# A change to a kernel

A Trainium2 kernel in raw Bass. Each change is traced through the code before it is run; then its result is given, and at the end why.

## The inputs

The reference program's inputs, by name, type and shape:

~~~text
x: float32 [16, 128, 512]
ctx_512: float32 [16, 128, 128]
L0_xattn_q_norm_w: float32 [512]
L0_xattn_k_norm_w: float32 [128]
L0_xattn_w_out: float32 [512, 512]
L0_ffn_w_up_q: int32 [2048, 512]
L0_ffn_w_up_scale: float32 [2048, 8]
L0_ffn_b_up: float32 [2048]
L0_ffn_w_up_lora_a: float32 [512, 16]
L0_ffn_w_up_lora_b: float32 [16, 2048]
L0_ffn_w_down_q: int32 [512, 2048]
L0_ffn_w_down_scale: float32 [512, 32]
L0_ffn_b_down: float32 [512]
L0_ffn_w_down_lora_a: float32 [2048, 16]
L0_ffn_w_down_lora_b: float32 [16, 512]
~~~

## The kernel

This version passes the check below. Parts that the changes do not touch are left out, as marked.

~~~python
from contextlib import ExitStack
import concourse.bass as bass
import numpy as np
from concourse import mybir
F32 = mybir.dt.float32
F32R = mybir.dt.float32r
F16 = mybir.dt.float16
I32 = mybir.dt.int32
ALU = mybir.AluOpType
ACT = mybir.ActivationFunctionType
AXX = mybir.AxisListType.X
P = 128
EPS = 1e-5
SCALE_STEPS = 17
XN_SCALE = 1024.0
Q_TOP, K_TOP = 2.0 ** 10, 2.0 ** 11
# ... lines 17 to 39 stand in the diff
    B, T, C = x.shape
    CK = ctx.shape[2]
    HD, NG = 32, 4
    NN = C // HD // NG
    H = wuq.shape[0]
    R = wua.shape[1]
    KC, HC = C // P, H // P
    HG = 4
# ... lines 48 to 59 stand in the diff
        def sem(name):
            return es.enter_context(nc.semaphore(name))
        wu_hi, wu_lo = sb("wu_hi", [P, KC, H], F16), sb("wu_lo", [P, KC, H], F16)
        wd_hi, wd_lo = sb("wd_hi", [P, HC, C], F16), sb("wd_lo", [P, HC, C], F16)
        wo_hi, wo_lo = sb("wo_hi", [P, NN, C], F32R), sb("wo_lo", [P, NN, C], F32R)
# ... lines 65 to 69 left out
        x2_hi = x2[:, 0:1024].bitcast(F16).rearrange("p (h t) -> p h t", h=HC)
        x2_lo = x2[:, 1024:2048].bitcast(F16).rearrange("p (h t) -> p h t", h=HC)
# ... lines 72 to 81 left out
        qw_bc, kw_bc = high_area[:, 2368:2368 + C], high_area[:, 2880:2880 + CK]
        R3 = 3 * R
# ... lines 84 to 91 left out
        cw, sw = sb("cw", [P, C]), sb("sw", [P, C])
        cwk, swk = sb("cwk", [P, CK]), sb("swk", [P, CK])
        tabs = sb("tabs", [P, 2 * P + 2 * HD])
        ident, mask = tabs[:, 0:P], tabs[:, P:2 * P]
        cos_s, sin_s = tabs[:, 2 * P:2 * P + HD], tabs[:, 2 * P + HD:]
# ... lines 97 to 106 left out
        ident16, minus16 = sb("ident16", [P, P], F16), sb("minus16", [P, P], F16)
# ... lines 108 to 114 left out
        arg, inv = sb("arg", [P, 2, 2]), sb("inv", [P, 2, 2])
        arg2, inv2 = sb("arg2", [P, 2]), sb("inv2", [P, 2])
        minus_half = sb("minus_half", [P, 2])
        nmax = sb("nmax", [P, 2, NN * NG])
        rsum, rinv = sb("rsum", [P, 2, NN * NG]), sb("rinv", [P, 2, NN * NG])
        s_up, s_dn = sb("s_up", [P, HC, C // QB]), sb("s_dn", [P, KC, H // QB])
        b_up = sb("b_up", [P, HC])
# ... lines 122 to 124 left out
        kap = sb("kap", [P, 8])
        su, sd = sb("su", [P, 1]), sb("sd", [P, 1])
        wmax, wpow2, wsq = sb("wmax", [P, 2]), sb("wpow2", [P, 2]), sb("wsq", [P, 2])
        arg_mul, arg_add, score_scale = sb("arg_mul", [P, 2]), sb("arg_add", [P, 2]), sb("score_scale", [P, 1])
        def bank(name):
            return es.enter_context(nc.psum_tensor(name, [P, 512], F32))
# ... lines 131 to 137 stand in the diff
        wq_in = [sem(f"wq_in{i}") for i in range(4)]
        down_bias_in, b_flat_in = sem("down_bias_in"), sem("b_flat_in")
        x_in = [sem(f"x_in{i}") for i in range(RING)]
# ... lines 141 to 145 left out
        scale_steps, scales_ready = sem("scale_steps"), sem("scales_ready")
        tables_ready, pool_consts = sem("tables_ready"), sem("pool_consts")
        norm_scale_steps = sem("norm_scale_steps")
        bias_scaled = sem("bias_scaled")
        a_high, a_low, b_high, b_low = sem("a_high"), sem("a_low"), sem("b_high"), sem("b_low")
        ident_cast, minus_cast, b_turned = sem("ident_cast"), sem("minus_cast"), sem("b_turned")
# ... lines 152 to 155 left out
        w_turned, w_high, w_rest, w_low = sem("w_turned"), sem("w_high"), sem("w_rest"), sem("w_low")
        x_stats, x_moments, ctx_sq = sem("x_stats"), sem("x_moments"), sem("ctx_sq")
        norm_args, norms = sem("norm_args"), sem("norms")
# ... lines 159 to 168 left out
        xn2_ready, xn2_turned, xn_high, xn_low = sem("xn2_ready"), sem("xn2_turned"), sem("xn_high"), sem("xn_low")
        up_done, x2_high, x2_low = sem("up_done"), sem("x2_high"), sem("x2_low")
        ff_read, down_done, down_read, y_base = sem("ff_read"), sem("down_done"), sem("down_read"), sem("y_base")
# ... lines 172 to 174 left out
            v = v.rearrange("p (h s d) -> p h s d", s=2, d=HD // 2)
            return v[:, :, ::-1, :] if swap else v
        def scale_of(t):
# ... lines 178 to 213 stand in the diff
            def load_batch(n):
                c = n % RING
                if n >= RING:
                    sp.wait_ge(x1_ready, n - RING + 1)
                sp.dma_start(xt[:, c, :], x[n]).then_inc(x_in[c], 16)
                if n >= RING:
                    sp.wait_ge(heads_out, n - RING + 1)
                sp.dma_start(kvt[:, c, :], ctx[n]).then_inc(kv_in[c], 16)
            def load_group(g):
                if g >= 4:
                    sp.wait_ge(w_turned, 4 * (g - 3))
                src = wuq_v[g] if g < 4 else wdq_v[g - 4]
                sp.dma_start(stage_i[:, g % 4], src).then_inc(wq_in[g % 4], 16)
            def store(n):
# ... lines 228 to 245 stand in the diff
            load_batch(3)
            sp.dma_start(bd_bc[:], bd.rearrange("(a n) -> a n", a=1).broadcast_to([P, C])).then_inc(down_bias_in, 16)
            sp.wait_ge(parts_empty, 2)
            for s in range(SLOTS):
                n = at(s, R_KLOW)
                if n is not None:
                    sp.wait_ge(k_low, n + 1)
                    sp.wait_ge(k_high, n + 1)
                    if n > 0:
                        sp.wait_ge(scores, 4 * n)
                    sp.dma_start_transpose(kT[:], k3[:].rearrange("p g a d -> p (g a d)")).then_inc(k_turned, 16)
                n = at(s, R_QLOW)
# ... lines 258 to 275 left out
        def _(pool):
# ... lines 277 to 281 left out
            pool.memset(ones8[:], 1.0).then_inc(pool_consts, 1)
            def rotary_tables(*tables):
                for dst, w, tab, swap in tables:
                    n = w.shape[1] // HD
                    pool.tensor_tensor(halves(dst[:], False), halves(w, swap),
                                       tab.rearrange("p (s d) -> p s d", s=2).unsqueeze(1).broadcast_to([P, n, 2, HD // 2]),
                                       ALU.mult).then_inc(tables_ready, 1)
            def dequant(t):
                g, j = divmod(t, 4)
                v, vi = stage[:, g % 4, j, :], stage_i[:, g % 4, j, :]
                pool.wait_ge(wq_in[g % 4], 16 * (g // 4 + 1))
                pool.tensor_scalar(v, vi, -7.5, 1.0, ALU.add, ALU.mult).then_inc(deq_g1, 1)
                pool.wait_ge(deq_g1, t + 1 - len([u for u in DVE_TILES if u < t]))
# ... lines 295 to 300 stand in the diff
                kv = kvt[:, c, :]
                if n > 0:
                    pool.wait_ge(k_low, n)
                pool.tensor_tensor(k_cos[:], kv, cwk[:], ALU.mult).then_inc(k_parts, 1)
                pool.tensor_tensor(halves(k_sin[:], False), halves(kv, True), halves(swk[:], False),
# ... lines 306 to 316 stand in the diff
                    if n is not None:
                        p = n % 2
                        pool.wait_ge(inv_sums, 4 * n + m + 1)
                        pool.tensor_tensor(pr[:, m], pr[:, m],
                                           rinv[:, p, 4 * m:4 * m + 4].unsqueeze(2).broadcast_to([P, NG, P]),
                                           ALU.mult).then_inc(probs, 1)
            def cosines(s):
                n = at(s, R_COSINES)
                if n is not None:
                    pool.wait_ge(x_centred, n + 1)
                    if n > 0:
                        pool.wait_ge(q_ready, n)
                    pool.tensor_tensor(t_cos[:], xc[:], cw[:], ALU.mult).then_inc(q_cos, 1)
            def norm_and_residual(s):
                n = at(s, R_POW2)
                if n is not None:
                    p = n % 2
                    pool.wait_ge(arg2_ready, n + 1)
                    pool.tensor_tensor(inv2[:, p:p + 1], arg2[:, p:p + 1], minus_half[:, 0:1],
                                       ALU.pow).then_inc(norm2, 1)
                n = at(s, R_NORM2)
                if n is not None:
# ... lines 339 to 341 left out
                    pool.wait_ge(x1_ready, n + 1)
                    if n >= 2:
                        pool.wait_ge(y_out[p], 16 * (n // 2))
# ... lines 345 to 368 stand in the diff
                          wda.rearrange("(c p) r -> p c r", p=P)).then_inc(scales_in, 16)
            act.dma_start(b_nat[:], bu.rearrange("(c p) -> c p", p=P)).then_inc(scales_in, 16)
            def order_wout():
                act.wait_ge(wout_in, 16)
                for j in range(KC):
                    act.activation(wo_nat[:, j, :].rearrange("p (n g d) -> p n g d", g=NG, d=HD),
                                   wo_raw[:, j, :].rearrange("p (g n d) -> p n g d", g=NG, d=HD),
                                   ACT.Copy).then_inc(wo_ordered, 1)
# ... lines 377 to 392 stand in the diff
                    act.wait_ge(a_turned, i + 1)
                    act.activation(dst, ff[i % 2][0:R3, :].bitcast(F16)[:, 0:n], ACT.Copy).then_inc(a_copied, 1)
# ... lines 395 to 405 stand in the diff
                    act.wait_ge(q_ready, n + 1)
                    if n > 0:
                        act.wait_ge(q_turned, 16 * n)
                    act.activation(q3[:, :, 0:3:2, :], q[:].rearrange("p (h d) -> p h d", d=HD).unsqueeze(2)
                                   .broadcast_to([P, NN * NG, 2, HD]), ACT.Copy).then_inc(q_high, 1)
            def split_heads_out(s):
                n = at(s, R_OSPLIT)
                if n is not None:
                    act.wait_ge(heads_out, n + 1)
                    act.activation(oT_hi[:].rearrange("p n t -> p (n t)"), tb[1][:], ACT.Copy).then_inc(o_high, 1)
            def exponentials(s):
                for m in range(NN):
                    n = at(s, R_EXP[m])
                    if n is not None:
                        p = n % 2
                        act.wait_ge(row_max, 4 * n + m + 1)
                        for g in range(NG):
                            j = 4 * m + g
                            last = act.activation(pr[:, m, g, :], pr[:, m, g, :], ACT.Exp,
# ... lines 425 to 436 stand in the diff
                    if n > 0:
# ... lines 438 to 449 stand in the diff
                    act.activation(xnT_hi[:, n % 2], kxb[:].rearrange("p (k t) -> p k t", k=KC),
                                   ACT.Copy, scale=XN_SCALE).then_inc(xn_high, 1)
            def hidden_high(s):
# ... lines 453 to 485 stand in the diff
                return pe.matmul(dst, src, ident[0:src.shape[0], 0:src.shape[0]], is_transpose=True, **kw)
            def spread_tops():
                pe.wait_ge(tops_ready, 7)
                turn(sbk[1][0:8, 0:P], tops[:], start=True, stop=True).then_inc(tops_turned, 1)
                pe.wait_ge(pool_consts, 2)
                pe.wait_ge(diag8_ready, 1)
                pe.matmul(tb[0][:, 0:8], ones8[:], diag8[:], start=True, stop=True).then_inc(tops_spread, 1)
            def wout_turn(m):
# ... lines 494 to 498 left out
                for j in range(KC):
                    last = turn(tb[m % 2][:, P * j:P * j + P], wo_nat[:, j, P * m:P * m + P], start=True, stop=True)
                last.then_inc(wo_turned, 1)
            def lora_turn():
# ... lines 503 to 505 left out
                for i, chunks in enumerate((range(0, 4), range(4, 12), range(12, 20))):
                    if i == 2:
                        pe.wait_ge(a_copied, 1)
                    for j, b in enumerate(chunks):
                        last = pe.transpose(ff[i % 2][0:R3, 64 * j:64 * j + 64].bitcast(F16),
                                            a_parts[:, b].rearrange("p k r -> p (k r)"), ident16[:])
                    last.then_inc(a_turned, 1)
# ... lines 513 to 525 stand in the diff
                    a, b = a_dn3[:, P * (t - UP_TILES):P * (t - UP_TILES) + P], b_dn3[:]
                pe.matmul(bank[:], a, b, start=True, stop=False, skip_group_check=True)
                if j == 0:
                    by_dve = len([u for u in DVE_TILES if u < 4 * g + 4])
                    pe.wait_ge(deq_v, by_dve)
                    pe.wait_ge(deq_g, 4 * g + 4 - by_dve)
                for i in range(4):
                    last = turn(bank[:, P * i:P * i + P], stage[:, g % 4, i, P * j:P * j + P],
                                start=False, stop=(i == 3), skip_group_check=True)
                last.then_inc(w_turned, 1)
            def weights_rest(t):
                if t == 0:
# ... lines 538 to 544 stand in the diff
                    if n is not None:
                        pe.wait_ge(probs, 4 * n + m + 1)
                        if m >= 2:
                            pe.wait_ge(probsT, 4 * n + m - 1)
                        elif n == 0:
                            pe.wait_ge(wo_low, NN - 1 + m)
# ... lines 551 to 554 left out
                        for g in range(NG):
                            last = turn(tb[m % 2][:, P * g:P * g + P], pr[:, m, g, :], start=True, stop=True)
                        last.then_inc(probs_turned, 1)
# ... lines 558 to 565 stand in the diff
            def products(s):
                for m in range(NN):
                    n = at(s, R_SCORES[m])
                    if n is not None:
                        if m == 0:
                            pe.wait_ge(q_turned, 16 * n + 16)
                            pe.wait_ge(k_turned, 16 * n + 16)
                            if n == 0:
                                pe.wait_ge(bias_scaled, 1)
                        if 4 * n + m >= 2:
                            pe.wait_ge(masked, 4 * n + m - 1)
                        for g in range(NG):
                            last = pe.matmul(sbk[m % 2][:, P * g:P * g + P], qT[0:HD3, 4 * m + g, :], kT[0:HD3, g, :],
# ... lines 579 to 581 left out
                if n is not None:
                    pe.wait_ge(probsT, 4 * n + 4)
                    for g in range(NG):
                        d = slice(HD * g, HD * g + HD)
                        last = pe.matmul(tb[1][d, :], kvt[:, n % RING, d], prT[:, g].rearrange("p n t -> p (n t)"),
# ... lines 587 to 589 left out
                if n is not None:
                    pe.wait_ge(o_low, n + 1)
                    if n == 0:
                        pe.wait_ge(wo_low, NN)
                    terms = ((oT_hi, wo_hi), (oT_lo, wo_hi), (oT_hi, wo_lo))
                    for i, (a, b) in enumerate(terms):
                        for m in range(NN):
                            last = pe.matmul(tb[0][:], a[:, m, :], b[:, m, :],
                                             start=(i == 0 and m == 0), stop=(i == 2 and m == NN - 1))
                    last.then_inc(projected, 1)
            def feed_forward(s):
                for g in range(4):
                    n = at(s, R_UP, g)
                    if n is not None:
                        if g == 0:
# ... lines 605 to 611 stand in the diff
                            cols = slice(P * (HG * g + h), P * (HG * g + h) + P)
                            for m in range(KC):
                                for i, (a, b) in enumerate(terms):
                                    last = pe.matmul(bank[:, P * h:P * h + P], a[:, m, cols], b[:, p, m, :],
                                                     start=(h == 0 and m == 0 and i == 0), stop=(m == KC - 1 and i == 2),
                                                     skip_group_check=True)
                        last.then_inc(up_done, 1)
                for part in range(4):
                    n = at(s, R_DOWN, part)
                    if n is not None:
                        if part == 0:
                            pe.wait_ge(*down_free[n])
                        pe.wait_ge(x2_low, 4 * n + part + 1)
                        if n == 0:
                            pe.wait_ge(w_low, UP_TILES + 4 * part + 4)
                        terms = ((x2_hi, wd_hi), (x2_lo, wd_hi), (x2_hi, wd_lo))
                        for h in range(HG * part, HG * part + HG):
                            for i, (a, b) in enumerate(terms):
                                last = pe.matmul(ff[down_bank[n]][:], a[:, h, :], b[:, h, :],
                                                 start=(h == 0 and i == 0), stop=(h == HC - 1 and i == 2))
# ... lines 632 to 656 stand in the diff
            def link(ins, wait=True):
                step[0] += 1
                ins.then_inc(scale_steps, 1)
                if wait:
                    dve.wait_ge(scale_steps, step[0])
            def norm_scales():
                done = [0]
                def link(ins, wait=True):
                    done[0] += 1
                    ins.then_inc(norm_scale_steps, 1)
                    if wait:
                        dve.wait_ge(norm_scale_steps, done[0])
# ... lines 669 to 678 left out
            def find_tops():
                dve.memset(tops[:], 0.0).then_inc(tops_zero, 1)
                dve.wait_ge(tops_zero, 1)
                dve.wait_ge(scales_in, 16 * 5)
                dve.wait_ge(b_flat_in, 16 * 2)
                for j, v in enumerate((s_up[:].rearrange("p a b -> p (a b)"), s_dn[:].rearrange("p a b -> p (a b)"),
                                       a_nat[:, 0:KC * R], a_nat[:, KC * R:], b_up_flat, b_dn_flat, b_nat[:])):
                    dve.tensor_reduce(tops[0:v.shape[0], j:j + 1], v, AXX, ALU.max,
                                      apply_absolute_value=True).then_inc(tops_ready, 1)
            def spread_tops():
                dve.wait_ge(tops_turned, 1)
                dve.tensor_reduce(top8[:], sbk[1][0:8, 0:P], AXX, ALU.max).then_inc(top8_ready, 1)
                dve.wait_ge(top8_ready, 1)
                dve.tensor_scalar(diag8[:], ident[0:8, 0:8], top8[:], None, ALU.mult).then_inc(diag8_ready, 1)
                dve.wait_ge(tops_spread, 1)
                dve.tensor_scalar(tops_all[:], tb[0][:, 0:8], 1.0, None, ALU.mult).then_inc(tops_taken, 1)
# ... lines 695 to 717 left out
            def lora_a_low():
                dve.wait_ge(a_high, 2)
                for cols, chunks, kx in ((slice(0, KC * R), slice(0, KC), 2), (slice(KC * R, None), slice(KC, None), 3)):
                    dve.scalar_tensor_tensor(a_parts[:, chunks, 1, :], a_nat[:, cols].rearrange("p (c r) -> p c r", r=R),
                                             kap[:, kx:kx + 1], a_parts[:, chunks, 0, :],
                                             ALU.mult, ALU.subtract).then_inc(a_low, 1)
            def lora_b_low(pieces):
                rows = slice(2 * R, R3)
                for i, (dst, src, kx) in tuple(enumerate(b_pieces))[pieces]:
                    dve.wait_ge(b_high, i + 1)
                    dve.scalar_tensor_tensor(dst[rows], src[rows], kap[rows, kx:kx + 1], dst[rows],
                                             ALU.mult, ALU.subtract).then_inc(b_low, 1)
# ... lines 730 to 733 left out
            def dequant(t):
                g, j = divmod(t, 4)
                dve.wait_ge(wq_in[g % 4], 16 * (g // 4 + 1))
                dve.scalar_tensor_tensor(stage[:, g % 4, j, :].rearrange("p (b c) -> p b c", c=QB),
                                         stage_i[:, g % 4, j, :].rearrange("p (b c) -> p b c", c=QB), -7.5,
                                         scale_of(t), ALU.add, ALU.mult).then_inc(deq_v, 1)
# ... lines 740 to 756 left out
            def hidden(s):
                for g in range(4):
                    n = at(s, R_UP, g + 1)
                    if n is not None:
                        dve.wait_ge(up_done, 4 * n + g + 1)
                        if 4 * n + g >= 2:
                            dve.wait_ge(x2_high, 4 * n + g - 1)
                        dve.scalar_tensor_tensor(z[:, g % 2], ff[up_bank[n, g]][:].rearrange("p (h t) -> p h t", h=HG), su[:],
                                                 b_up[:, HG * g:HG * g + HG].unsqueeze(2).broadcast_to([P, HG, P]),
                                                 ALU.mult, ALU.add).then_inc(ff_read, 1)
# ... lines 767 to 774 left out
            def input_stats(s):
                n = at(s, R_STATS)
                if n is not None:
                    dve.wait_ge(x_in[n % RING], 16 * (n // RING + 1))
                    dve.bn_stats(stats[:, n % 2, :], xt[:, n % RING, :]).then_inc(x_stats, 1)
            def input_moments(s):
                n = at(s, R_STATS)
                if n is not None:
# ... lines 783 to 785 left out
                    dve.tensor_scalar(arg[:, p, 1:2], ssq[:, p:p + 1], arg_mul[:, 1:2], arg_add[:, 1:2],
                                      ALU.mult, ALU.add).then_inc(norm_args, 1)
                    dve.bn_aggr(mv[:, p, :], stats[:, p, :]).then_inc(x_moments, 1)
                    dve.wait_ge(x_moments, n + 1)
                    dve.tensor_scalar(arg[:, p, 0:1], mv[:, p, 1:2], arg_mul[:, 0:1], arg_add[:, 0:1],
                                      ALU.mult, ALU.add).then_inc(norm_args, 1)
            def centre(s):
                n = at(s, R_CENTRE)
                if n is not None:
                    p = n % 2
                    dve.wait_ge(norms, n + 1)
                    if n > 0:
# ... lines 798 to 803 stand in the diff
                    if n == 0:
                        dve.wait_ge(tables_ready, 4)
                    dve.tensor_tensor(halves(t_sin[:], False), halves(xc[:], True), halves(sw[:], False),
                                      ALU.mult).then_inc(q_sin, 1)
            def residual(s):
                n = at(s, R_X1)
# ... lines 810 to 822 left out
            def mask_and_max(s):
                for m in range(NN):
                    n = at(s, R_MASK[m])
                    if n is not None:
                        p = n % 2
                        dve.wait_ge(scores, 4 * n + m + 1)
                        dve.scalar_tensor_tensor(pr[:, m], sbk[m % 2][:].rearrange("p (g t) -> p g t", g=NG), score_scale[:],
                                                 mask.unsqueeze(1).broadcast_to([P, NG, P]),
                                                 ALU.mult, ALU.add).then_inc(masked, 1)
                        dve.wait_ge(masked, 4 * n + m + 1)
                        dve.tensor_reduce(nmax[:, p, 4 * m:4 * m + 4], pr[:, m], AXX, ALU.min).then_inc(row_max, 1)
            def queries(s):
                n = at(s, R_QLOW)
                if n is not None:
                    dve.wait_ge(q_high, n + 1)
                    dve.tensor_tensor(q3[:, :, 1, :], q[:].rearrange("p (h d) -> p h d", d=HD), q3[:, :, 0, :],
                                      ALU.subtract).then_inc(q_low, 1)
            def attention_late(s):
# ... lines 841 to 860 left out
                if n is not None:
                    dve.wait_ge(xn_high, n + 1)
                    dve.scalar_tensor_tensor(xnT_lo[:, n % 2], kxb[:].rearrange("p (k t) -> p k t", k=KC),
                                             XN_SCALE, xnT_hi[:, n % 2], ALU.mult, ALU.subtract).then_inc(xn_low, 1)
            def result(s):
                n = at(s, R_RESULT)
                if n is not None:
# ... lines 868 to 870 left out
                    dve.scalar_tensor_tensor(y[:, p, :], ff[down_bank[n]][:], sd[:], y[:, p, :],
                                             ALU.mult, ALU.add).then_inc(down_read, 1)
# ... lines 873 to 908 stand in the diff
def shape_tables(T=128, HD=32, theta=10000.0):
    f = np.float32
# ... lines 911 to 931 left out
~~~

## The check

Each version is built for the chip and then run in the instruction-level simulator with its race detector on. The run must end, and the outputs must be finite and agree with the reference within bounds. A version can fail by a data race, a semaphore race, a deadlock, NaN or inf, wrong values, a read of memory that it has not written, or a refusal by the build. The simulator fills memory that was never written with NaN and refuses most reads of bytes that still belong to an earlier tile.

## Change 1, to the kernel above

~~~diff
--- before.py
+++ after.py
@@ -17,23 +17,23 @@
 W_TOP, A_TOP, X2_TOP = 2.0 ** 13, 2.0 ** 10, 2.0 ** 14
 BIG = 1e30
 PERIOD = 8
-R_STATS, R_CENTRE, R_SINES, R_COSINES, R_ROPE = (0, 1), (1, 2), (1, 3), (1, 4), (2, 6)
-R_KSPLIT, R_KLOW = (1, 3), (1, 4)
-R_QSPLIT, R_QLOW = (2, 7), (2, 8)
-R_SCORES = ((4, 11), (5, 12), (6, 13), (7, 14))
-R_MASK = ((5, 12), (6, 13), (7, 14), (8, 15))
-R_EXP = ((6, 13), (7, 14), (8, 15), (9, 16))
-R_PROBS = ((7, 14), (8, 15), (9, 16), (10, 17))
-R_PT = ((8, 15), (9, 16), (10, 17), (11, 18))
-R_PV, R_OSPLIT, R_PROJ, R_X1, R_POW2, R_NORM2, R_TURN2 = (12, 20), (13, 21), (13, 21), (14, 22), (14, 23), (15, 24), (16, 25)
-R_UP, R_DOWN = (18, 26), (22, 30)
-R_RESULT = (26, 34)
+R_STATS, R_CENTRE, R_SINES, R_COSINES, R_ROPE = (0, 3, 8, 12), (1, 4, 9, 13), (1, 4, 10, 14), (1, 4, 10, 15), (2, 5, 12, 17)
+R_KSPLIT, R_KLOW = (1, 4, 10, 14), (1, 5, 11, 15)
+R_QSPLIT, R_QLOW = (2, 5, 12, 18), (2, 6, 13, 19)
+R_SCORES = ((4, 8, 16, 23), (4, 9, 17, 24), (5, 10, 18, 25), (5, 11, 19, 26))
+R_MASK = R_SCORES
+R_EXP = ((5, 9, 17, 24), (5, 10, 18, 25), (6, 11, 19, 26), (6, 12, 20, 27))
+R_PROBS = ((6, 10, 18, 25), (6, 11, 19, 26), (7, 12, 20, 27), (7, 13, 21, 28))
+R_PT = ((7, 11, 19, 26), (7, 12, 20, 27), (8, 13, 21, 28), (8, 14, 22, 29))
+R_PV, R_OSPLIT, R_PROJ, R_X1 = (9, 16, 24, 32), (9, 16, 24, 32), (10, 17, 25, 33), (10, 17, 25, 33)
+R_POW2, R_NORM2, R_TURN2 = (10, 17, 26, 34), (11, 18, 27, 35), (12, 19, 28, 36)
+R_UP, R_DOWN, R_RESULT = (13, 21, 29, 37), (17, 25, 33, 41), (21, 29, 37, 45)
 UP_TILES, DOWN_TILES = 16, 16
 TILES = UP_TILES + DOWN_TILES
-TILE_AT = tuple(2 + (3 * t) // 4 if t < UP_TILES else 14 + (t - 16) // 2 if t < 26 else t - 7 for t in range(TILES))
-DEQ_LEAD = 4
-DVE_TILES = tuple(range(0, TILES, 2))
-WOUT_AT = 4
+TILE_AT = (3, 3, 4, 4, 5, 5, 6, 6, 7, 8, 8, 9, 10, 10, 11, 11, 12, 12, 13, 13, 14, 14, 15, 15, 16, 16, 17, 17, 18, 18, 19, 19)
+DEQ_AT = (2, 2, 2, 2, 3, 3, 4, 4, 5, 5, 6, 6, 7, 8, 8, 9, 9, 10, 10, 11, 11, 12, 12, 13, 13, 13, 14, 14, 15, 15, 16, 16)
+DVE_TILES = (0, 1, 2, 4, 5, 6, 8, 10, 12, 14, 16, 18, 20, 22, 24, 26, 28, 30)
+WOUT_AT = 3
 RING = 4
 def build(nc, x, ctx, qw, kw, wo, wuq, wus, bu, wua, wub, wdq, wds, bd, wda, wdb,
           tabs_d, out):
@@ -48,12 +48,12 @@
     QB = 64
     SC = float(np.float32(1.0) / np.sqrt(np.float32(HD)))
     assert T == P and CK == P and B == 16 and HC == 16 and KC == 4 and NN == 4
-    SLOTS = PERIOD * (B - 2) + R_RESULT[1] + 1
+    SLOTS = PERIOD * (B - 4) + R_RESULT[3] + 1
     def at(s, r, after=0):
-        if s - after == r[0]:
-            return 0
-        n, rest = divmod(s - after - r[1], PERIOD)
-        return n + 1 if rest == 0 and 0 <= n < B - 1 else None
+        if s - after in r[0:3]:
+            return r.index(s - after)
+        n, rest = divmod(s - after - r[3], PERIOD)
+        return n + 3 if rest == 0 and 0 <= n < B - 3 else None
     with ExitStack() as es:
         def sb(name, shape, dt=F32):
             return es.enter_context(nc.sbuf_tensor(name, shape, dt))
@@ -131,7 +131,7 @@
         ff = [bank("ff0"), bank("ff1")]
         sbk = [bank("sb0"), bank("sb1")]
         tb = [bank("tb0"), bank("tb1")]
-        kxb = bank("kxb")
+        wb, kxb = bank("wb"), bank("kxb")
         norm_w_in = sem("norm_w_in")
         consts_in, scales_in, wout_in = sem("consts_in"), sem("scales_in"), sem("wout_in")
         b_in = sem("b_in")
@@ -178,36 +178,44 @@
             g, j = divmod(t, 4)
             v = s_up[:, t, :] if g < 4 else s_dn[:, j, 8 * (g - 4):8 * (g - 4) + 8]
             return v.unsqueeze(2).broadcast_to([P, 8, QB])
+        def tile_bank(t):
+            return kxb if t % 2 else wb
         def tiles_at(s):
             return [t for t in range(TILES) if TILE_AT[t] == s]
+        def rests_at(s):
+            done = len([t for t in range(TILES) if TILE_AT[t] <= s])
+            before = len([t for t in range(TILES) if TILE_AT[t] < s])
+            first = before if before == TILES or at(s, R_TURN2) is not None else max(before - 1, 0)
+            last = done if done == TILES or at(s + 1, R_TURN2) is not None else max(done - 1, 0)
+            return list(range(first, last))
         def tiles_to_dequantise(s):
-            return [t for t in range(TILES) if max(TILE_AT[4 * (t // 4)] - DEQ_LEAD + t % 4, 1) == s]
+            return [t for t in range(TILES) if DEQ_AT[t] == s]
         b_pieces = ((b_up3[:, 0:512], b_up_in[:, 0:512], 4), (b_up3[:, 512:], b_up_in[:, 512:], 4),
                     (b_dn3[:], b_dn_in, 5))
-        tile_bank, up_bank, down_bank, up_taken = {}, {}, {}, {}
-        tile_free, up_free, down_free = {}, {}, {}
-        freed_by = [None, None]
-        taken, last_bank, down_holds = 0, 1, None
+        tile_free, turn_free, up_bank, up_free, down_bank, down_free = {}, {}, {}, {}, {}, {}
+        freed_by, last_bank, last_turn = [None, None], 1, None
         for s in range(SLOTS):
+            n = at(s, R_TURN2)
+            if n is not None:
+                turn_free[n] = last_turn
+                last_turn = (xn_low, n + 1)
             for t in tiles_at(s):
-                last_bank = 1 - down_holds if down_holds is not None else 1 - last_bank
-                tile_bank[t], tile_free[t] = last_bank, freed_by[last_bank]
-                freed_by[last_bank] = (w_low, t + 1)
+                if t % 2:
+                    tile_free[t] = last_turn
+                    last_turn = (w_low, t + 1)
+                else:
+                    tile_free[t] = (w_low, t - 1) if t > 0 else None
             for g in range(4):
                 n = at(s, R_UP, g)
                 if n is not None:
-                    down_holds = None
                     last_bank = 1 - last_bank
                     up_bank[n, g], up_free[n, g] = last_bank, freed_by[last_bank]
-                    taken += 1
-                    up_taken[n, g] = taken
-                    freed_by[last_bank] = (ff_read, taken)
+                    freed_by[last_bank] = (ff_read, 4 * n + g + 1)
             n = at(s, R_DOWN)
             if n is not None:
                 last_bank = 1 - last_bank
                 down_bank[n], down_free[n] = last_bank, freed_by[last_bank]
                 freed_by[last_bank] = (down_read, n + 1)
-                down_holds = last_bank
         block = es.enter_context(nc.Block())
         @block.sync
         def _(sp):
@@ -228,18 +236,17 @@
                 sp.wait_ge(down_read, n + 1)
                 sp.dma_start(out[n], y[:, n % 2, :]).then_inc(y_out[n % 2], 16)
             load_batch(0)
-            sp.dma_start(s_up[:], wus.rearrange("(c p) b -> p c b", p=P)).then_inc(scales_in, 16)
-            sp.dma_start(s_dn[:], wds.rearrange("(c p) b -> p c b", p=P)).then_inc(scales_in, 16)
             for src, dst in ((kw, kw_bc), (qw, qw_bc)):
                 n = src.shape[0]
                 sp.dma_start(dst, src.rearrange("(a n) -> a n", a=1).broadcast_to([P, n])).then_inc(norm_w_in, 16)
+            sp.dma_start(s_dn[:], wds.rearrange("(c p) b -> p c b", p=P)).then_inc(scales_in, 16)
             load_group(0)
             for i in range(3):
                 sp.dma_start(b_up_in[R * i:R * i + R], wub).then_inc(b_in, 16)
                 sp.dma_start(b_dn_in[R * i:R * i + R], wdb).then_inc(b_in, 16)
-            load_batch(1)
             load_group(1)
             sp.dma_start(wo_raw, wo.rearrange("(j p) c -> p j c", p=P)).then_inc(wout_in, 16)
+            load_batch(1)
             load_group(2)
             load_group(3)
             load_batch(2)
@@ -295,6 +302,10 @@
                 pool.wait_ge(scales_ready, 2)
                 pool.tensor_tensor(v.rearrange("p (b c) -> p b c", c=QB), v.rearrange("p (b c) -> p b c", c=QB),
                                    scale_of(t), ALU.mult).then_inc(deq_g, 1)
+            def norm_factors(n):
+                p = n % 2
+                pool.wait_ge(norm_args, 2 * n + 2)
+                pool.tensor_tensor(inv[:, p, :], arg[:, p, :], minus_half[:], ALU.pow).then_inc(norms, 1)
             def keys(n):
                 c, p = n % RING, n % 2
                 pool.wait_ge(kv_in[c], 16 * (n // RING + 1))
@@ -306,11 +317,14 @@
                                    ALU.mult).then_inc(k_parts, 1)
                 pool.wait_ge(k_parts, 2 * n + 2)
                 pool.tensor_tensor(k_sum[:], k_cos[:], k_sin[:], ALU.add).then_inc(k_summed, 1)
-                pool.wait_ge(norm_args, 2 * n + 2)
-                pool.tensor_tensor(inv[:, p, :], arg[:, p, :], minus_half[:], ALU.pow).then_inc(norms, 1)
                 pool.wait_ge(norms, n + 1)
                 pool.wait_ge(k_summed, n + 1)
                 pool.tensor_tensor(k[:], k_sum[:], inv[:, p, 1:2].broadcast_to([P, CK]), ALU.mult).then_inc(k_ready, 1)
+            def lora_b_high():
+                pool.wait_ge(scale_steps, SCALE_STEPS)
+                pool.wait_ge(b_in, 16 * 6)
+                for dst, src, kx in b_pieces:
+                    pool.tensor_scalar(dst, src, kap[0:R3, kx:kx + 1], None, ALU.mult).then_inc(b_high, 1)
             def probabilities(s):
                 for m in range(NN):
                     n = at(s, R_PROBS[m])
@@ -345,24 +359,30 @@
                     pool.tensor_tensor(y[:, p, :], x1[:, p, :], bd_bc[:], ALU.add).then_inc(y_base, 1)
             pool.wait_ge(norm_w_in, 16 * 2)
             pool.wait_ge(consts_in, 16)
-            rotary_tables((cwk, kw_bc, cos_s, False), (swk, kw_bc, sin_s, True))
-            pool.wait_ge(tables_ready, 2)
+            rotary_tables((cwk, kw_bc, cos_s, False), (swk, kw_bc, sin_s, True), (cw, qw_bc, cos_s, False))
+            pool.wait_ge(pool_consts, 1)
+            norm_factors(0)
+            rotary_tables((sw, qw_bc, sin_s, True),)
+            pool.wait_ge(tables_ready, 4)
+            cosines(1)
             keys(0)
-            rotary_tables((cw, qw_bc, cos_s, False), (sw, qw_bc, sin_s, True))
-            pool.wait_ge(tables_ready, 4)
+            lora_b_high()
             for s in range(1, SLOTS):
                 probabilities(s)
-                cosines(s)
+                if s > 1:
+                    cosines(s)
                 for t in tiles_to_dequantise(s):
                     if t not in DVE_TILES:
                         dequant(t)
                 n = at(s, R_STATS)
                 if n is not None:
+                    norm_factors(n)
                     keys(n)
                 norm_and_residual(s)
         @block.scalar
         def _(act):
             act.dma_start(tabs[:], tabs_d).then_inc(consts_in, 16)
+            act.dma_start(s_up[:], wus.rearrange("(c p) b -> p c b", p=P)).then_inc(scales_in, 16)
             act.dma_start(a_nat[:, 0:KC * R].rearrange("p (c r) -> p c r", r=R),
                           wua.rearrange("(c p) r -> p c r", p=P)).then_inc(scales_in, 16)
             act.dma_start(a_nat[:, KC * R:].rearrange("p (c r) -> p c r", r=R),
@@ -377,16 +397,13 @@
             def wout_high(m):
                 act.wait_ge(wo_turned, m + 1)
                 act.activation(wo_hi[:, m, :], tb[m % 2][:], ACT.Copy).then_inc(wo_high, 1)
-            def lora_high():
+            def lora_a_high():
                 act.wait_ge(scale_steps, SCALE_STEPS)
                 for cols, chunks, kx in ((slice(0, KC * R), slice(0, KC), 2), (slice(KC * R, None), slice(KC, None), 3)):
                     src = a_nat[:, cols].rearrange("p (c r) -> p c r", r=R)
                     act.activation(a_parts[:, chunks, 0:3:2, :],
                                    src.unsqueeze(2).broadcast_to([P, src.shape[1], 2, R]),
                                    ACT.Identity, scale=kap[:, kx:kx + 1]).then_inc(a_high, 1)
-                act.wait_ge(b_in, 16 * 6)
-                for dst, src, kx in b_pieces:
-                    act.activation(dst, src, ACT.Identity, scale=kap[0:R3, kx:kx + 1]).then_inc(b_high, 1)
             def lora_copy():
                 for i, dst in enumerate((a_up3[:], a_dn3[:, 0:1024], a_dn3[:, 1024:2048])):
                     n = 1024 if i else 512
@@ -395,11 +412,11 @@
             def weights(t):
                 act.wait_ge(w_turned, t + 1)
                 dst = wu_hi[:, t % 4, 512 * (t // 4):512 * (t // 4) + 512] if t < UP_TILES else wd_hi[:, t - UP_TILES, :]
-                act.activation(dst, ff[tile_bank[t]][:], ACT.Copy).then_inc(w_high, 1)
+                act.activation(dst, tile_bank(t)[:], ACT.Copy).then_inc(w_high, 1)
             def weights_low(t):
                 act.wait_ge(w_rest, t + 1)
                 dst = wu_lo[:, t % 4, 512 * (t // 4):512 * (t // 4) + 512] if t < UP_TILES else wd_lo[:, t - UP_TILES, :]
-                act.activation(dst, ff[tile_bank[t]][:], ACT.Copy).then_inc(w_low, 1)
+                act.activation(dst, tile_bank(t)[:], ACT.Copy).then_inc(w_low, 1)
             def split_queries(s):
                 n = at(s, R_QSPLIT)
                 if n is not None:
@@ -425,12 +442,13 @@
                                                   bias=nmax[:, p, j:j + 1], scale=-1.0,
                                                   accum_out=rsum[:, p, j:j + 1])
                         last.then_inc(exps, 1)
-            def attention(s):
+            def squares(s):
                 n = at(s, R_STATS)
                 if n is not None:
                     act.wait_ge(kv_in[n % RING], 16 * (n // RING + 1))
                     act.activation(sq_junk[:], kvt[:, n % RING, :], ACT.Square,
                                    accum_out=ssq[:, n % 2:n % 2 + 1]).then_inc(ctx_sq, 1)
+            def split_keys(s):
                 n = at(s, R_KSPLIT)
                 if n is not None:
                     act.wait_ge(k_ready, n + 1)
@@ -438,12 +456,14 @@
                         act.wait_ge(k_turned, 16 * n)
                     act.activation(k3[:, :, 0:2, :], k[:].rearrange("p (g d) -> p g d", d=HD).unsqueeze(2)
                                    .broadcast_to([P, NG, 2, HD]), ACT.Copy).then_inc(k_high, 1)
+            def copy_probabilities(s):
                 for m in range(NN):
                     n = at(s, R_PT[m])
                     if n is not None:
                         act.wait_ge(probs_turned, 4 * n + m + 1)
                         act.activation(prT[:, :, m, :], tb[m % 2][:].rearrange("p (g t) -> p g t", g=NG),
                                        ACT.Copy).then_inc(probsT, 1)
+            def turned_second_norm(s):
                 n = at(s, R_TURN2)
                 if n is not None:
                     act.wait_ge(xn2_turned, n + 1)
@@ -453,33 +473,36 @@
                 for g in range(4):
                     n = at(s, R_UP, g + 1)
                     if n is not None:
-                        act.wait_ge(ff_read, up_taken[n, g])
+                        act.wait_ge(ff_read, 4 * n + g + 1)
                         act.activation(x2_hi[:, HG * g:HG * g + HG, :], z[:, g % 2], ACT.Relu).then_inc(x2_high, 1)
             for s in range(SLOTS):
-                if s == 1:
-                    lora_high()
+                hidden_high(s)
+                squares(s)
+                split_heads_out(s)
+                turned_second_norm(s)
+                split_keys(s)
+                split_queries(s)
                 if s == 2:
+                    lora_a_high()
+                if s == 3:
                     lora_copy()
-                hidden_high(s)
-                split_heads_out(s)
-                split_queries(s)
-                ts = tiles_at(s)
-                for i, t in enumerate(ts):
+                copy_probabilities(s)
+                exponentials(s)
+                for t in tiles_at(s):
                     weights(t)
-                    if i > 0:
+                    if t - 1 in rests_at(s):
                         weights_low(t - 1)
-                attention(s)
-                for t in ts[-1:]:
-                    weights_low(t)
+                for t in rests_at(s):
+                    if t + 1 not in tiles_at(s):
+                            weights_low(t)
+                if s == WOUT_AT - 1:
+                    order_wout()
+                if WOUT_AT <= s < WOUT_AT + NN:
+                    wout_high(s - WOUT_AT)
                 if s == 0:
                     act.wait_ge(consts_in, 16)
                     act.activation(ident16[:], ident, ACT.Copy).then_inc(ident_cast, 1)
                     act.activation(minus16[:], ident, ACT.Copy, scale=-1.0).then_inc(minus_cast, 1)
-                if s == WOUT_AT - 1:
-                    order_wout()
-                if WOUT_AT <= s < WOUT_AT + NN:
-                    wout_high(s - WOUT_AT)
-                exponentials(s)
         @block.tensor
         def _(pe):
             def turn(dst, src, **kw):
@@ -513,13 +536,13 @@
             def weights(t):
                 if t < 2:
                     pe.wait_ge(a_copied, 3)
-                else:
+                if tile_free[t]:
                     pe.wait_ge(*tile_free[t])
                 g, j = divmod(t, 4)
                 if t in (0, UP_TILES // 4):
                     pe.wait_ge(b_high, 1 if t == 0 else 3)
                     pe.wait_ge(b_low, 1 if t == 0 else 3)
-                bank = ff[tile_bank[t]]
+                bank = tile_bank(t)
                 if t < UP_TILES:
                     a, b = a_up3[:, P * j:P * j + P], b_up3[:, 512 * g:512 * g + 512]
                 else:
@@ -538,7 +561,7 @@
                     pe.wait_ge(minus_cast, 1)
                 pe.wait_ge(w_high, t + 1)
                 hi = wu_hi[:, t % 4, 512 * (t // 4):512 * (t // 4) + 512] if t < UP_TILES else wd_hi[:, t - UP_TILES, :]
-                pe.matmul(ff[tile_bank[t]][:], minus16[:], hi, start=False, stop=True, skip_group_check=True).then_inc(w_rest, 1)
+                pe.matmul(tile_bank(t)[:], minus16[:], hi, start=False, stop=True, skip_group_check=True).then_inc(w_rest, 1)
             def turns(s):
                 for m in range(NN):
                     n = at(s, R_PT[m])
@@ -558,8 +581,8 @@
                 n = at(s, R_TURN2)
                 if n is not None:
                     pe.wait_ge(xn2_ready, n + 1)
-                    if n > 0:
-                        pe.wait_ge(xn_low, n)
+                    if turn_free[n]:
+                        pe.wait_ge(*turn_free[n])
                     for m in range(KC):
                         last = turn(kxb[:, P * m:P * m + P], xn2[:, P * m:P * m + P], start=True, stop=True)
                     last.then_inc(xn2_turned, 1)
@@ -605,7 +628,8 @@
                             pe.wait_ge(xn_low, n + 1)
                         if n == 0:
                             pe.wait_ge(w_low, 4 * g + 4)
-                        pe.wait_ge(*up_free[n, g])
+                        if up_free[n, g]:
+                            pe.wait_ge(*up_free[n, g])
                         bank, p = ff[up_bank[n, g]], n % 2
                         terms = ((wu_hi, xnT_hi), (wu_hi, xnT_lo), (wu_lo, xnT_hi))
                         for h in range(HG):
@@ -632,25 +656,25 @@
                         if part == 3:
                             last.then_inc(down_done, 1)
             for s in range(SLOTS):
+                products(s)
                 turns(s)
                 if s == 0:
                     pe.wait_ge(consts_in, 16)
                     pe.wait_ge(scales_in, 16 * 5)
                     turn(sbk[0][:, 0:HC], b_nat[:], start=True, stop=True).then_inc(b_turned, 1)
                     spread_tops()
-                if s == 1:
+                if s == 2:
                     lora_turn()
-                ts = tiles_at(s)
-                for i, t in enumerate(ts):
+                for t in tiles_at(s):
                     weights(t)
-                    if i > 0:
+                    if t - 1 in rests_at(s):
                         weights_rest(t - 1)
+                for t in rests_at(s):
+                    if t + 1 not in tiles_at(s):
+                            weights_rest(t)
                 if WOUT_AT <= s < WOUT_AT + NN:
                     wout_turn(s - WOUT_AT)
                 feed_forward(s)
-                for t in ts[-1:]:
-                    weights_rest(t)
-                products(s)
         @block.vector
         def _(dve):
             step = [0]
@@ -798,6 +822,7 @@
                         dve.wait_ge(q_cos, n)
                     dve.tensor_scalar(xc[:], xt[:, n % RING, :], mv[:, p, 0:1], inv[:, p, 0:1],
                                       ALU.subtract, ALU.mult).then_inc(x_centred, 1)
+            def sines(s):
                 n = at(s, R_SINES)
                 if n is not None:
                     dve.wait_ge(x_centred, n + 1)
@@ -873,36 +898,34 @@
             for s in range(SLOTS):
                 result(s)
                 sums_and_rope(s)
+                hidden(s)
+                input_stats(s)
+                if s == 0:
+                    find_tops()
+                    norm_scales()
+                input_moments(s)
+                if s == 0:
+                    spread_tops()
+                centre(s)
                 if s == 1:
                     find_scales()
+                sines(s)
+                mask_and_max(s)
+                queries(s)
+                attention_late(s)
+                if s == 2:
+                    lora_a_low()
+                    dve.wait_ge(b_turned, 1)
+                    dve.tensor_scalar(b_up[:], sbk[0][:, 0:HC], kap[:, 6:7], None, ALU.mult).then_inc(bias_scaled, 1)
+                residual(s)
                 for t in tiles_to_dequantise(s):
                     if t in DVE_TILES:
                         dequant(t)
-                if s == 1:
-                    lora_a_low()
-                    dve.wait_ge(b_turned, 1)
-                    dve.tensor_scalar(b_up[:], sbk[0][:, 0:HC], kap[:, 6:7], None, ALU.mult).then_inc(bias_scaled, 1)
                 if WOUT_AT < s <= WOUT_AT + NN:
                     wout_low(s - WOUT_AT - 1)
-                hidden(s)
-                if s == 0:
-                    input_stats(s)
-                    norm_scales()
-                    input_moments(s)
-                    find_tops()
-                    spread_tops()
-                else:
-                    input_stats(s)
-                    centre(s)
-                residual(s)
-                mask_and_max(s)
-                queries(s)
                 hidden_low(s)
-                if s > 0:
-                    input_moments(s)
-                attention_late(s)
-                if s in (1, 2):
-                    lora_b_low(slice(0, 1) if s == 1 else slice(1, 3))
+                if s in (2, 3):
+                    lora_b_low(slice(0, 1) if s == 2 else slice(1, 3))
 _INS = ["x", "ctx_512", "L0_xattn_q_norm_w", "L0_xattn_k_norm_w", "L0_xattn_w_out",
         "L0_ffn_w_up_q", "L0_ffn_w_up_scale", "L0_ffn_b_up", "L0_ffn_w_up_lora_a", "L0_ffn_w_up_lora_b",
         "L0_ffn_w_down_q", "L0_ffn_w_down_scale", "L0_ffn_b_down", "L0_ffn_w_down_lora_a", "L0_ffn_w_down_lora_b"]
~~~

### Trace

1. Hunks in order.
 - The R_ tables go from two to four entries, and TILE_AT, DEQ_AT, DVE_TILES and WOUT_AT change.
 - SLOTS and `at` follow.
 - `wb` is a new bank beside `kxb`.
 - `rests_at`, `tile_free`, `turn_free`, `up_free` and `down_free` are rebuilt.
 - SP loads are reordered: `s_up` goes to ACT's queue and `load_batch(1)` comes later.
 - Pool gains `norm_factors` and `lora_b_high`, and the prelude calls `cosines(1)`.
 - ACT, PE and DVE slot bodies are reordered, and weight tiles leave `ff` for `wb`/`kxb`.

2. Banks: ff0, ff1, sb0, sb1, tb0, tb1, wb, kxb are 8 banks of 2 KiB. The Trainium skill (PSUM) gives 8 per partition, so this fills PSUM exactly. No SBUF tensor is added in the printed hunks.

3. `at`: n = 0, 1, 2 come from the first three entries, n = 3 at r[3], then every 8 slots. n = 15 gives RESULT 45+96 = 141, and SLOTS = 8*12+46 = 142. The last batch is stored.

4. Do weight tiles and the second-norm turn collide in `kxb`? In slot 3, tile 0 is in wb and tile 1 in kxb, both with free None; `rests_at(3)` is [0]. Tile 2 waits w_low 1, tile 3 waits w_low 2. In slot 10 tiles are 12 and 13, rests 11 and 12. In slot 11 tiles are 14 and 15, first is 13, and since TURN2 falls in slot 12 last is 16, so rests are 13, 14, 15. PE runs weights(14), rest(13), weights(15), rest(14), rest(15); ACT runs the matching sequence. The turn for n=0 waits `(w_low, 16)`, whose work is already issued in slot 11. Slot 12 has tiles 16 and 17 and rest 16; tile 17 waits (xn_low, 1). DVE reaches that in slot 12 after ACT's `turned_second_norm`, which precedes ACT's weights. In slot 18 rests reach 29, so turn n=1 has (w_low, 30). In slot 19 tile 31 waits (xn_low, 2) and rests are 30, 31. Turn n=2 waits (w_low, 32), n=3 waits (xn_low, 3). Every conflict has a wait and no cycle appears.

5. Do ff banks stay guarded? Ups of n=0 take ff0, ff1, ff0, ff1 in slots 13 to 16, with None for the first two. The earlier users are the LoRA transposes; `pe.wait_ge(a_copied, 3)` at tiles 0 and 1 stands earlier in PE's queue, so the ACT reads are over. Down n=0 takes ff0 over 17 to 20; up(1,0) at 21 takes ff1 behind ff_read 4, up(1,1) takes ff0 behind down_read 1, from `result(21)`. Later batches repeat 37 to 40, 41 to 44, 45, so ups never interleave with another batch and the count 4n+g+1 is correct.

6. Dequantisation: group 0 is all in slot 2 for tile 0 in slot 3; tile 7 in slot 4 for tile 4 in slot 5; 15 in 9 for 12 in 10; 19 in 11 for 16 in 12; 23 in 13 for 20 in 14; 31 in 16 for 28 in 18. Pool's first tile is 3: deq_g1 target 4-3 = 1; tile 7 gives 8-6 = 2. PE's counts for group 0 are deq_v 3, deq_g 1. All agree.

7. Prelude cycle? Pool `norm_factors(0)` needs norm_args 2, made by DVE slot 0. DVE slot 0 also needs scales_in 80: one SP load and four ACT loads make 5*16. `spread_tops` needs pool_consts 2, issued before Pool blocks. Then DVE `centre(1)` waits norms 1, Pool `cosines` waits x_centred 1, and `sines` waits tables_ready 4, already issued by Pool. `lora_b_high` needs 17 scale steps from DVE slot 1, where `find_scales` precedes `sines`. No loop in the printed lines. The memset order behind `pool_consts, 1` is partly left out.

8. `lora_b_high` on Pool: the destinations are SBUF pieces and the scalar is [P,1] in SBUF, so no PSUM operand. b_high is raised three times; DVE waits i+1, PE waits 1 and then 3. The b_low pieces come in slots 2 and 3, before tile 0 (slot 3, order through the wait) and tile 4 (slot 5).

9. LoRA turning: PE slot 2 needs a_low from DVE slot 2; its third part waits a_copied 1 from ACT slot 3. ACT reaches it, since `order_wout` waits only on wout_in, and `squares(3)` only on kv_in.

10. Is `pr` overwritten before its transpose? For n=1, mask m=0 is in slot 8, while turns m=2, 3 of n=0 also run in slot 8, after products. Mask m=0 touches pr[:,0], turned in slot 7, before the score product. The Trainium skill (TensorE) has matmuls complete in program order, so `scores` covers it. m=2 comes at 10. For n=4 mask is 31, the last turn of n=3 is 29. Closed.

11. kT with early keys: n=3 has KLOW 15 while scores of n=2 run 16 to 19. SP waits scores 12 and stalls until slot 19. q_turned 48 (slot 13) and k_turned 48 (slot 11) were issued before, so PE can proceed. Later n=4: SP stalls from 23 to 26 with Q of n=3 issued in 19. The placement of group loads 4 to 7 on SP is left out; their w_turned targets are met by slot 11.

12. prT and tb: n=3 copies start at 26, PV of n=2 is 24; n=4 is 34 against 32. wout turns run 3 to 6; n=0 turns in 7 wait wo_low 3 and 4, the last made at the end of DVE slot 7, with no visible DVE dependence on those turns. Closed as printed.

13. Same-slot cycles: `hidden_high` leads ACT and needs DVE `hidden`, behind only `result` and `sums_and_rope`. Exponentials are one slot before PROBS in every column, so sums at PROBS need only earlier ACT work. The slot in which sums run is left out.

14. DVE now calls `attention_late` before `residual`, with X1 and POW2 both in slot 10 for n=0. If the second-norm statistics sat in `attention_late`, DVE would wait on itself; those bodies are left out, so no failure is shown.

15. inv, arg and ssq alternate by n%2. `norm_factors(2)` needs norm_args 6, issued on DVE after centre(0); ACT's square for n=2 follows its k_ready 1 wait, which implies norms 1. Closed.

16. Weighing: no printed line gives a race or cycle. The riskiest new access is the sharing of kxb by odd tiles and second-norm turns, closed by `pe.wait_ge(*turn_free[n])` and `tile_free`. The remaining risk is a deadlock through the reordered DVE calls or SP's unseen load slots. The forecast is a pass.

Verdict before the run: it passes the check (chance of passing: 77 in 100).

### Result

The version passed the check.

## Why change 1 passed

A near version failed with a data race:

~~~text
RaceCondition: Single-core race (core 0)
READ(minus_half) without proper synchronization with prior op WRITE(minus_half) which is Pool instruction #9, but this READ is only synchronized with Pool instructions through #4.
Prior Instruction I-298 :  PL Memset out=[dt.float32@minus_half_set:[[2, 128], [1, 2]]] mode=Const constant=3204448256  update:S[pool_consts]++1
Current Instruction I-306 :  PL TensorTensor wait:S[norm_args]>=2 out=[dt.float32@inv_set:[[4, 128], [1, 2]]] in=[dt.float32@arg_set:[[4, 128], [1, 2]], dt.float32@minus_half_set:[[2, 128], [1, 2]]] op=AluOpType.pow  update:S[norms]++1
~~~

From that version to this one (the hunks that bear on the fault; 11 others are left out):

~~~diff
--- before.py
+++ after.py
@@ -350,4 +361,5 @@
             pool.wait_ge(consts_in, 16)
             rotary_tables((cwk, kw_bc, cos_s, False), (swk, kw_bc, sin_s, True), (cw, qw_bc, cos_s, False))
+            pool.wait_ge(pool_consts, 1)
             norm_factors(0)
             rotary_tables((sw, qw_bc, sin_s, True),)
~~~

The easiest place to break was the Pool prelude. The change takes the `ALU.pow` out of `keys` and runs `norm_factors(0)` before `keys(0)`. That operation reads `minus_half`, which a Pool memset writes.

In the kernel before the change, the same read stood behind `pool.wait_ge(tables_ready, 2)` and `pool.wait_ge(k_parts, 2 * n + 2)`. Both wait on Pool work issued after the rotary tables began, which is likely what covered the memset. The move leaves both waits behind.

The new line `pool.wait_ge(pool_consts, 1)` replaces them. The near version lacks it, and its message names the pair: memset I-298, Pool instruction #9, which updates `pool_consts`, and TensorTensor I-306, which waits only for `norm_args` >= 2. The read was synchronised with Pool only through #4. `norm_args` comes from DVE and did not carry the memset's completion.

The bound of 1 fits: the `ones8` memset also adds 1, and PE waits for 2. The `minus_half` memset line is left out, so its place before `ones8` is likely rather than printed.

The rule comes from the message: program order on Pool alone does not count as synchronisation for a read after a write. The Trainium skill (GPSIMD engine reference) warns of this across different Q7 cores. Whether the missing wait would harm this pair on a chip is not run.

The trace in hindsight. The forecast was right. Step 7 came nearest to the deciding point: it met `norm_factors(0)` and `pool_consts`, but tested only for a cycle and left "The memset order behind `pool_consts, 1` is partly left out". It never asked what `norm_factors(0)` reads, so the `minus_half` risk was not closed. Step 16 named `kxb` sharing as the riskiest access. Step 4's slots and semaphore values recount correctly, but the near version's failure lies elsewhere. Steps 7, 11, 12, 13 and 14 touched left-out lines, and step 8 took the LoRA buffers' placement in SBUF from undeclared names. In the simulator, the pass settles the open doubts about SP's unseen group loads, the sums' slot, and `attention_late` standing before `residual`.

To carry over. When an operation moves ahead of waits it used to follow, list every operand it reads, constants included, and check that a remaining wait covers each writer, even one on the same Pool queue.
